# A change to a kernel

A Trainium2 kernel in Tile for eight cores. Each change is traced through the code before it is run; then its result is given, and at the end why.

## The reference

~~~python
import numpy as np
import jax
import jax.numpy as jnp
def _softmax(x, axis=-1):
    return jax.nn.softmax(x, axis=axis)
def _gelu(x):
    return jax.nn.gelu(x, approximate=True)
def _silu(x):
    return jax.nn.silu(x)
def _sigmoid(x):
    return jax.nn.sigmoid(x)
def _layernorm(x, axis=-1, eps=1e-05):
    m = jnp.mean(x, axis=axis, keepdims=True)
    v = jnp.var(x, axis=axis, keepdims=True)
    return (x - m) / jnp.sqrt(v + eps)
def _scatter_add(tgt, idx, src, axis=0):
    return tgt.at[idx].add(src)
def _segment_sum(src, seg, n):
    return jax.ops.segment_sum(src, seg, n)
kernel_name = 'mk_flamingo_gated_d1_seqx_r4_17a505'
def setup_float32(seed: int=0):
    np.random.seed(seed)
    _w = jnp.asarray
    def _rec_inputs():
        import jax
        import jax.numpy as jnp
        _rk = jax.random.key(0)
        x = 7.22e-05 + 1 * jax.random.normal(jax.random.fold_in(_rk, 1), (8, 112, 256), jnp.float32)
        _lenS = 112 - jax.random.randint(jax.random.fold_in(_rk, 7), (8,), 0, max(1, 112 // 4) + 1, jnp.int32)
        _lenS2 = 375 - jax.random.randint(jax.random.fold_in(_rk, 8), (8,), 0, max(1, 375 // 4) + 1, jnp.int32)
        _ctx_1024P = jax.random.normal(jax.random.fold_in(_rk, 11), (8, 16, 256), jnp.float32)
        _ctx_1024c = jax.random.dirichlet(jax.random.fold_in(_rk, 511), 0.3 * jnp.ones((16,), jnp.float32), (8, 375))
        _ctx_1024t = jnp.einsum('bsk,bkd->bsd', _ctx_1024c, _ctx_1024P)
        _ctx_1024t = _ctx_1024t * jax.lax.rsqrt(jnp.mean(jnp.square(_ctx_1024t)) + 1e-12) * 0.953939
        ctx_1024 = -4.77421e-07 + 0.031248 * (_ctx_1024t + 0.3 * jax.random.normal(jax.random.fold_in(_rk, 611), (8, 375, 256), jnp.float32))
        _g = jax.random.normal(jax.random.fold_in(_rk, 9001), (2, 1), jnp.float32)
        _g = jnp.sign(_g) * jnp.maximum(jnp.abs(_g), 1.0) + (_g == 0) * 1.0
        g_xattn = _g[0]
        g_ffn = _g[1]
        return (x, ctx_1024, g_xattn, g_ffn)
    x, ctx_1024, g_xattn, g_ffn = _rec_inputs()
    def _L0_xattn_setup():
        import jax, jax.numpy as jnp
        import numpy as np
        E, T, H, F = (8, 256, 256, 1024)
        key = jax.random.key(0)
        k1, k2, k3 = jax.random.split(key, 3)
        x = jax.random.normal(k1, (E, T, H), dtype=jnp.float32)
        w1 = jax.random.normal(k2, (E, F, H), dtype=jnp.float32) * (1.0 / np.sqrt(H))
        w2 = jax.random.normal(k3, (E, F, H), dtype=jnp.float32) * (1.0 / np.sqrt(F))
        return {'x': x, 'w1': w1, 'w2': w2}
    _L0_xattn_all = _L0_xattn_setup()
    _L0_xattn_in = {k: v for k, v in _L0_xattn_all.items() if k in ()}
    del _L0_xattn_all
    def _L0_ffn_setup():
        import jax, jax.numpy as jnp
        import numpy as np
        B, S, D, H, E = (4, 512, 256, 1024, 8)
        key = jax.random.key(0)
        ks = jax.random.split(key, 8)
        s_d = 1.0 / np.sqrt(D)
        s_h = 1.0 / np.sqrt(H)
        return {'x': jax.random.normal(ks[0], (B, S, D), dtype=jnp.float32), 'gate_w': jax.random.uniform(ks[1], (E, D), jnp.float32, -s_d, s_d), 'gate_b': jax.random.uniform(ks[2], (E,), jnp.float32, -s_d, s_d), 'w1': jax.random.uniform(ks[3], (E, H, D), jnp.float32, -s_d, s_d), 'b1': jax.random.uniform(ks[4], (E, H), jnp.float32, -s_d, s_d), 'w2': jax.random.uniform(ks[5], (E, D, H), jnp.float32, -s_h, s_h), 'b2': jax.random.uniform(ks[6], (E, D), jnp.float32, -s_h, s_h)}
    _L0_ffn_all = _L0_ffn_setup()
    _L0_ffn_in = {k: v for k, v in _L0_ffn_all.items() if k in ('gate_w', 'gate_b', 'w1', 'b1', 'w2', 'b2')}
    del _L0_ffn_all
    return {'x': x, 'ctx_1024': ctx_1024, 'g_xattn': g_xattn, 'g_ffn': g_ffn, 'L0_ffn_gate_w': _L0_ffn_in['gate_w'], 'L0_ffn_gate_b': _L0_ffn_in['gate_b'], 'L0_ffn_w1': _L0_ffn_in['w1'], 'L0_ffn_b1': _L0_ffn_in['b1'], 'L0_ffn_w2': _L0_ffn_in['w2'], 'L0_ffn_b2': _L0_ffn_in['b2']}
def reference_float32(x, ctx_1024, g_xattn, g_ffn, L0_ffn_gate_w, L0_ffn_gate_b, L0_ffn_w1, L0_ffn_b1, L0_ffn_w2, L0_ffn_b2):
    import jax
    import jax.numpy as jnp
    def _L0_xattn_ref(x, w1, w2):
        import jax, jax.numpy as jnp
        import numpy as np
        E, T, H, F = (8, 256, 256, 1024)
        h = jnp.einsum('eth,efh->etf', x, w1)
        g = jax.nn.gelu(h, approximate=True)
        out = jnp.einsum('etf,efh->eth', g, w2)
        return out
    def _L0_ffn_ref(x, gate_w, gate_b, w1, b1, w2, b2):
        import jax, jax.numpy as jnp
        import numpy as np
        B, S, D, H, E = (4, 512, 256, 1024, 8)
        b, s, d = x.shape
        xf = x.reshape(-1, d)
        logits = xf @ gate_w.T + gate_b
        top1 = jnp.argmax(logits, axis=-1)
        out = jnp.zeros_like(xf)
        n_experts = w1.shape[0]
        for e in range(n_experts):
            h = jax.nn.relu(xf @ w1[e].T + b1[e])
            y = h @ w2[e].T + b2[e]
            out = out + jnp.where((top1 == e)[:, None], y, jnp.zeros((), y.dtype))
        return out.reshape(b, s, d)
    x = x + jnp.tanh(g_xattn[0]) * _L0_xattn_ref(_layernorm(x, axis=-1), ctx_1024, ctx_1024)
    x = x + jnp.tanh(g_ffn[0]) * _L0_ffn_ref(_layernorm(x, axis=-1), L0_ffn_gate_w, L0_ffn_gate_b, L0_ffn_w1, L0_ffn_b1, L0_ffn_w2, L0_ffn_b2)
    return x
_drawn_inputs = setup_float32
def setup_float32(seed=0):
    import zlib
    import numpy as np
    out = dict(_drawn_inputs(seed))
    spreads = {}
    factors = {'L0_ffn_b1': 5.832, 'L0_ffn_b2': 4.603}
    for name, (base, spread) in spreads.items():
        noise = np.random.default_rng([zlib.crc32(name.encode()), seed]).standard_normal(out[name].shape)
        drawn = base * np.exp(spread * noise) if base else spread * noise
        out[name] = jnp.asarray(drawn.astype(out[name].dtype))
    for name, factor in factors.items():
        out[name] = (out[name] * factor).astype(out[name].dtype)
    return out
def setup_inputs():
    return {k: jnp.asarray(v).astype(jnp.bfloat16) for k, v in setup_float32(0).items()}
def reference(**inputs):
    out = reference_float32(**{k: v.astype(jnp.float32) for k, v in inputs.items()})
    return jax.tree.map(lambda v: v.astype(jnp.bfloat16), out)
~~~

## The kernel

This version passes the check below.

~~~python
from concourse import mybir
import concourse.bass as bass
AF = mybir.ActivationFunctionType
OP = mybir.AluOpType
AX = mybir.AxisListType
F32 = mybir.dt.float32
BF = mybir.dt.bfloat16
F16 = mybir.dt.float16
U32 = mybir.dt.uint32
GROUPS = [list(range(8))]
T, D, FC, H, E = 112, 256, 375, 1024, 8
SL = 16
EPS = 1e-5
def input_shard_spec():
    c = ("core_a", "core_b", "hbm")
    return {
        "x": (c, None, None),
        "ctx_1024": (c, None, None),
        "L0_ffn_w1": (c, None, None),
        "L0_ffn_b1": (c, None),
        "L0_ffn_w2": (c, None, None),
        "L0_ffn_b2": (c, None),
    }
def kernel(tc, ins, outs):
    nc = tc.nc
    V, A, P, PE = nc.vector, nc.scalar, nc.gpsimd, nc.tensor
    out = outs[0]
    NM = 3
    CAP = NM * SL
    with (
        tc.sbuf_pool(name="sb", bufs=1) as sb,
        tc.psum_pool(name="pt", bufs=2) as pt,
        tc.psum_pool(name="ps", bufs=1) as ps,
        tc.psum_pool(name="pb", bufs=4) as pb,
    ):
        x_sb = sb.tile([T, D], BF, name="x_sb")
        nc.sync.dma_start(out=x_sb[:], in_=ins["x"][0])
        ctx = sb.tile([125, 3, 264], BF, name="ctx")
        cv = ins["ctx_1024"][0].rearrange("(p c) d -> p c d", c=3)
        A.dma_start(out=ctx[0:112, :, 0:256], in_=cv[0:112])
        nc.sync.dma_start(out=ctx[112:125, :, 0:256], in_=cv[112:125])
        gw = sb.tile([E, D], BF, name="gw")
        nc.sync.dma_start(out=gw[:], in_=ins["L0_ffn_gate_w"][:, :])
        gg = sb.tile([128, 2], BF, name="gg")
        P.dma_start(out=gg[:, 0:1], in_=ins["g_xattn"][:].unsqueeze(0).to_broadcast([128, 1]))
        P.dma_start(out=gg[:, 1:2], in_=ins["g_ffn"][:].unsqueeze(0).to_broadcast([128, 1]))
        gb = sb.tile([T, E], BF, name="gb")
        P.dma_start(out=gb[:], in_=ins["L0_ffn_gate_b"][:].unsqueeze(0).to_broadcast([T, E]))
        w1 = sb.tile([128, 8, D], BF, name="w1")
        nc.sync.dma_start(out=w1[:], in_=ins["L0_ffn_w1"][0].rearrange("(c p) d -> p c d", p=128))
        w2 = sb.tile([128, 2, H], BF, name="w2")
        A.dma_start(out=w2[:], in_=ins["L0_ffn_w2"][0].rearrange("(k p) h -> p k h", p=128))
        b1r = sb.tile([8, 128], BF, name="b1r")
        nc.sync.dma_start(out=b1r[:], in_=ins["L0_ffn_b1"][0].rearrange("(c p) -> c p", p=128))
        b2r = sb.tile([1, D], BF, name="b2r")
        nc.sync.dma_start(out=b2r[:], in_=ins["L0_ffn_b2"][:, :])
        ident = sb.tile([128, 128], BF, name="ident")
        V.memset(ident[:], 0.0)
        P.affine_select(out=ident[:], in_=ident[:], compare_op=OP.not_equal, fill=1.0, base=0,
                        pattern=[[-1, 128]], channel_multiplier=1)
        ones = sb.tile([128, 128], BF, name="ones")
        V.memset(ones[:], 1.0)
        tri = sb.tile([T, T], BF, name="tri")
        P.affine_select(out=tri[:], in_=ones[0:T, 0:T], compare_op=OP.is_gt, fill=0.0, base=0,
                        pattern=[[1, T]], channel_multiplier=-1)
        io = sb.tile([T, NM, E, SL], F16, name="io")
        P.iota(io[:], pattern=[[SL, NM], [128, E], [1, SL]], base=0, channel_multiplier=0,
               allow_small_or_imprecise_dtypes=True)
        io8 = sb.tile([T, E], BF, name="io8")
        P.iota(io8[:], pattern=[[1, E]], base=0, channel_multiplier=0, allow_small_or_imprecise_dtypes=True)
        mhalf = sb.tile([T, 1], F32, name="mhalf")
        V.memset(mhalf[:], -0.5)
        tg = sb.tile([128, 2], F32, name="tg")
        A.activation(tg[:], gg[:], AF.Tanh)
        st1 = sb.tile([T, 6], F32, name="st1")
        V.bn_stats(st1[:], x_sb[:])
        mv1 = sb.tile([T, 2], F32, name="mv1")
        V.bn_aggr(mv1[:], st1[:])
        ve1 = sb.tile([T, 1], F32, name="ve1")
        V.tensor_scalar(ve1[:], mv1[:, 1:2], EPS, None, OP.add)
        rs1 = sb.tile([T, 1], F32, name="rs1")
        P.tensor_tensor(rs1[:], ve1[:], mhalf[:], OP.pow)
        z1 = sb.tile([T, D], BF, name="z1")
        V.tensor_scalar(z1[:], x_sb[:], mv1[:, 0:1], rs1[:], OP.subtract, OP.mult)
        ctxT = sb.tile([128, 2, 3, 125], BF, name="ctxT")
        tctx = pt.tile([128, 2, 3, 128], BF, name="tctx", tag="tp")
        for k in range(2):
            for c in range(3):
                PE.transpose(tctx[:, k, c, 0:125], ctx[:, c, k * 128 : k * 128 + 128], ident[0:125, 0:125])
        A.activation(ctxT[:, 0], tctx[:, 0, :, 0:125], AF.Copy)
        V.tensor_copy(ctxT[:, 1], tctx[:, 1, :, 0:125])
        z1T = sb.tile([128, 2, T], BF, name="z1T")
        tz = pt.tile([128, 2, T], BF, name="tz", tag="tp")
        for k in range(2):
            PE.transpose(tz[:, k, :], z1[:, k * 128 : k * 128 + 128], ident[0:T, 0:T])
        V.tensor_copy(z1T[:], tz[:])
        hp = pb.tile([125, 3, T], F32, name="hp", tag="b")
        for c in range(3):
            for k in range(2):
                PE.matmul(hp[:, c, :], ctxT[:, k, c, :], z1T[:, k, :], start=(k == 0), stop=(k == 1))
        g = sb.tile([125, 3, T], BF, name="g")
        A.activation(g[:], hp[:], AF.Gelu_apprx_tanh)
        xT = sb.tile([128, 2, T], BF, name="xT")
        tx = pt.tile([128, 2, T], BF, name="tx", tag="tp")
        for k in range(2):
            PE.transpose(tx[:, k, :], x_sb[:, k * 128 : k * 128 + 128], ident[0:T, 0:T])
        A.activation(xT[:], tx[:], AF.Copy)
        gwT = sb.tile([128, 2, E], BF, name="gwT")
        tgw = pt.tile([128, 2, E], BF, name="tgw", tag="tp")
        for k in range(2):
            PE.transpose(tgw[:, k, :], gw[:, k * 128 : k * 128 + 128], ident[0:E, 0:E])
        A.activation(gwT[:], tgw[:], AF.Copy)
        gsp = ps.tile([128, 5, E], F32, name="gsp", tag="s")
        for k in range(2):
            PE.matmul(gsp[0:T, 0, :], ones[:, 0:T], gwT[:, k, :], start=(k == 0), stop=(k == 1))
        for k in range(2):
            PE.matmul(gsp[0:T, 1, :], xT[:, k, :], gwT[:, k, :], start=(k == 0), stop=(k == 1))
        for c in range(3):
            for k in range(2):
                PE.matmul(gsp[0:125, 2 + c, :], ctxT[:, k, c, :], gwT[:, k, :], start=(k == 0), stop=(k == 1))
        A.activation(ctx[:, :, 256:264], gsp[0:125, 2:5, :], AF.Copy)
        gsn = sb.tile([T, E], F32, name="gsn")
        A.activation(gsn[:], gsp[0:T, 0, :], AF.Copy, scale=-1.0)
        xe = sb.tile([T, 264], F32, name="xe")
        A.activation(xe[:, 256:264], gsp[0:T, 1, :], AF.Copy)
        P.tensor_copy(xe[:, 0:256], x_sb[:])
        ap_ = pb.tile([T, 264], F32, name="ap_", tag="b")
        for c in range(3):
            PE.matmul(ap_[:], g[:, c, :], ctx[:, c, :], start=(c == 0), stop=(c == 2))
        xm = sb.tile([T, 264], F32, name="xm")
        V.scalar_tensor_tensor(xm[:], ap_[:], tg[0:T, 0:1], xe[:], OP.mult, OP.add)
        st2 = sb.tile([T, 6], F32, name="st2")
        V.bn_stats(st2[:], xm[:, 0:256])
        mv2 = sb.tile([T, 2], F32, name="mv2")
        V.bn_aggr(mv2[:], st2[:])
        ve2 = sb.tile([T, 1], F32, name="ve2")
        V.tensor_scalar(ve2[:], mv2[:, 1:2], EPS, None, OP.add)
        rs2 = sb.tile([T, 1], F32, name="rs2")
        P.tensor_tensor(rs2[:], ve2[:], mhalf[:], OP.pow)
        lc = sb.tile([T, E], F32, name="lc")
        V.scalar_tensor_tensor(lc[:], gsn[:], mv2[:, 0:1], xm[:, 256:264], OP.mult, OP.add)
        lg = sb.tile([T, E], F32, name="lg")
        V.scalar_tensor_tensor(lg[:], lc[:], rs2[:], gb[:], OP.mult, OP.add)
        z2 = sb.tile([T, D], BF, name="z2")
        V.tensor_scalar(z2[:], xm[:, 0:256], mv2[:, 0:1], rs2[:], OP.subtract, OP.mult)
        mx = sb.tile([T, 8], F32, name="mx")
        V.max(mx[:], lg[:])
        mi = sb.tile([T, 8], U32, name="mi")
        V.max_index(mi[:], mx[:], lg[:])
        ef = sb.tile([T, 1], F32, name="ef")
        V.tensor_copy(ef[:], mi[:, 0:1])
        oh = sb.tile([T, E], BF, name="oh")
        V.tensor_scalar(oh[:], io8[:], ef[:], None, OP.is_equal)
        pos = ps.tile([T, E], F32, name="pos", tag="s")
        PE.matmul(pos[:], tri[:], oh[:], start=True, stop=True)
        e128 = sb.tile([T, 1], F32, name="e128")
        V.tensor_scalar(e128[:], ef[:], 128.0, None, OP.mult)
        pj = sb.tile([T, E], F32, name="pj")
        pf = sb.tile([T, 1], F32, name="pf")
        V.scalar_tensor_tensor(pj[:], pos[:], 0.0, oh[:], OP.add, OP.mult, accum_out=pf[:])
        S = sb.tile([T, NM, E, SL], BF, name="S")
        V.tensor_scalar(S[:], io[:], pf[:], e128[:], OP.subtract, OP.is_equal)
        snd = sb.tile([128, E, 2, NM, SL], BF, name="snd")
        rcv = sb.tile([128, E, 2, NM, SL], BF, name="rcv")
        ysb = sb.tile([128, NM, D], BF, name="ysb")
        yr = sb.tile([128, NM, D], BF, name="yr")
        fin = sb.tile([T, D], BF, name="fin")
        every = sb.tile([T, 8, D], BF, name="every")
        for k in range(2):
            dp = pb.tile([128, NM, E, SL], F32, name="dp", tag="b")
            PE.matmul(dp[:], z2[:, k * 128 : k * 128 + 128], S[:], start=True, stop=True)
            if k == 0:
                A.activation(snd[:, :, 0].rearrange("p e m s -> p m e s"), dp[:], AF.Copy)
            else:
                V.tensor_copy(snd[:, :, 1].rearrange("p e m s -> p m e s"), dp[:])
        with tc.collective(replica_groups=GROUPS, shared_outs=[rcv[:], yr[:], every[:]], sems=NM + 2) as cc:
            inc = cc.remote_dma_broadcast_einops(rcv[:], snd[:], remote_sem=cc.sems[0], rearrange="R p S k m f -> S p R k m f")
            cc.wait_inc(cc.sems[0], inc, acquire=[rcv[:]])
            w1T = sb.tile([128, 2, H], BF, name="w1T")
            for k in range(2):
                tw = pt.tile([128, 8, 128], BF, name="tw", tag="tp")
                for c in range(8):
                    PE.transpose(tw[:, c, :], w1[:, c, k * 128 : k * 128 + 128], ident[:])
                for j in range(2):
                    (A.copy if j == 0 else V.tensor_copy)(w1T[:, k, j * 512 : j * 512 + 512], tw[:, 4 * j : 4 * j + 4, :])
            w2T = sb.tile([128, 8, D], BF, name="w2T")
            for q in range(2):
                tw = pt.tile([128, 4, D], BF, name="tw", tag="tp")
                for c in range(4):
                    for k in range(2):
                        cc_ = q * 4 + c
                        PE.transpose(tw[:, c, k * 128 : k * 128 + 128], w2[:, k, cc_ * 128 : cc_ * 128 + 128], ident[:])
                for j in range(2):
                    (A.copy if j == 0 else V.tensor_copy)(w2T[:, q * 4 + 2 * j : q * 4 + 2 * j + 2, :], tw[:, 2 * j : 2 * j + 2, :])
            b1T = sb.tile([128, 8], F32, name="b1T")
            tb = pt.tile([128, 8], BF, name="tb", tag="tp")
            PE.transpose(tb[:], b1r[:], ident[0:8, 0:8])
            A.copy(b1T[:], tb[:])
            ST = sb.tile([128, NM, T], BF, name="ST")
            tst = pt.tile([128, NM, T], BF, name="tst", tag="tp")
            for m in range(NM):
                PE.transpose(tst[:, m, :], S[:, m], ident[0:T, 0:T])
            A.copy(ST[:], tst[:])
            hT = sb.tile([128, 8, NM, E, SL], BF, name="hT")
            for c in range(8):
                fp = pb.tile([128, NM, E, SL], F32, name="fp", tag="b")
                for k in range(2):
                    PE.matmul(fp[:], w1T[:, k, c * 128 : c * 128 + 128], rcv[:, :, k].rearrange("p r m s -> p m r s"), start=(k == 0), stop=(k == 1))
                if c % 2 == 0:
                    A.activation(hT[:, c], fp[:], AF.Relu, bias=b1T[:, c : c + 1])
                else:
                    V.tensor_scalar(hT[:, c], fp[:], b1T[:, c : c + 1], 0.0, OP.add, OP.max)
            for m in range(NM):
                yp = pb.tile([128, D], F32, name="yp", tag="b")
                for c in range(8):
                    PE.matmul(yp[:], hT[:, c, m], w2T[:, c, :], start=(c == 0), stop=False)
                PE.matmul(yp[:], ones[0:1, 0:128], b2r[:], start=False, stop=True)
                if m % 2 == 0:
                    V.tensor_scalar(ysb[:, m, :], yp[:], tg[:, 1:2], None, OP.mult)
                else:
                    A.activation(ysb[:, m, :], yp[:], AF.Copy, scale=tg[:, 1:2])
                inc = cc.remote_dma_broadcast_einops(yr[:, m, :], ysb[:, m, :], remote_sem=cc.sems[1 + m],
                                                     rearrange="R (S a) d -> S (R a) d")
                cc.wait_inc(cc.sems[1 + m], inc, acquire=[yr[:, m, :]])
            op_ = pb.tile([T, D], F32, name="op_", tag="b")
            for m in range(NM):
                PE.matmul(op_[:], ST[:, m, :], yr[:, m, :], start=(m == 0), stop=(m == NM - 1))
            V.tensor_tensor(fin[:], op_[:], xm[:, 0:256], OP.add)
            inc = cc.remote_dma_broadcast_einops(every[:], fin[:], remote_sem=cc.sems[NM + 1], repeat="R p f -> S p R f")
            cc.wait_inc(cc.sems[NM + 1], inc, acquire=[every[:]])
        nc.sync.dma_start(out=out[:].rearrange("r p f -> p r f"), in_=every[:])
~~~

## The check

Each version is built for the chip and then run in the instruction-level simulator with its race detector on. The run must end, and the outputs must be finite and agree with the reference within bounds. A version can fail by a data race, a semaphore race, a deadlock, NaN or inf, wrong values, a read of memory that it has not written, or a refusal by the build. The simulator fills memory that was never written with NaN and refuses most reads of bytes that still belong to an earlier tile. Tile gives a tile its slot at its first write; tiles of one tag take their slots in the order in which the code first writes them, while other ready work may be reordered; a deadlock over slots is found when the kernel is built. The race detector takes semaphore waits and drains, with what follows from them, as order. Queue order serves between TensorE's matmuls and transposes, except in the row-tile case below; on another engine it does not order a compute instruction's write after an earlier compute instruction's read, whatever the distance. It also counts as data races, when nothing orders them, two engines on one PSUM bank and 32-partition quadrant, reads included; two matmuls from different row tiles of one tiling mode into one bank and quadrant; and two Pool instructions in which different Q7 cores both read or both write the same 16 partitions, the cores being counted from each operand's start partition. A wait on an engine's compute instruction covers its earlier compute instructions. Most reads of SBUF or PSUM bytes last written under another tensor's name are refused, padding included.

## Change 1, to the kernel above

~~~diff
--- before.py
+++ after.py
@@ -6,11 +6,12 @@
 F32 = mybir.dt.float32
 BF = mybir.dt.bfloat16
 F16 = mybir.dt.float16
-U32 = mybir.dt.uint32
 GROUPS = [list(range(8))]
-T, D, FC, H, E = 112, 256, 375, 1024, 8
+T, D, H, E = 112, 256, 1024, 8
 SL = 16
+NM = 3
 EPS = 1e-5
+BIG = 4096
 def input_shard_spec():
     c = ("core_a", "core_b", "hbm")
     return {
@@ -25,81 +26,91 @@
     nc = tc.nc
     V, A, P, PE = nc.vector, nc.scalar, nc.gpsimd, nc.tensor
     out = outs[0]
-    NM = 3
-    CAP = NM * SL
+    PIECES = [(0, 1), (1, 3)]
     with (
         tc.sbuf_pool(name="sb", bufs=1) as sb,
         tc.psum_pool(name="pt", bufs=2) as pt,
-        tc.psum_pool(name="ps", bufs=1) as ps,
-        tc.psum_pool(name="pb", bufs=4) as pb,
+        tc.psum_pool(name="px", bufs=1) as px,
+        tc.psum_pool(name="pb", bufs=3) as pb,
     ):
-        x_sb = sb.tile([T, D], BF, name="x_sb")
-        nc.sync.dma_start(out=x_sb[:], in_=ins["x"][0])
-        ctx = sb.tile([125, 3, 264], BF, name="ctx")
+        xz = sb.tile([T, 264], BF, name="xz")
+        V.memset(xz[:, D:264], 0.0)
+        x_sb = xz[:, 0:D]
+        nc.sync.dma_start(out=x_sb, in_=ins["x"][0])
+        ctx = sb.tile([125, 3, D], BF, name="ctx")
         cv = ins["ctx_1024"][0].rearrange("(p c) d -> p c d", c=3)
-        A.dma_start(out=ctx[0:112, :, 0:256], in_=cv[0:112])
-        nc.sync.dma_start(out=ctx[112:125, :, 0:256], in_=cv[112:125])
+        A.dma_start(out=ctx[0:112], in_=cv[0:112])
+        nc.sync.dma_start(out=ctx[112:125], in_=cv[112:125])
         gw = sb.tile([E, D], BF, name="gw")
         nc.sync.dma_start(out=gw[:], in_=ins["L0_ffn_gate_w"][:, :])
         gg = sb.tile([128, 2], BF, name="gg")
-        P.dma_start(out=gg[:, 0:1], in_=ins["g_xattn"][:].unsqueeze(0).to_broadcast([128, 1]))
-        P.dma_start(out=gg[:, 1:2], in_=ins["g_ffn"][:].unsqueeze(0).to_broadcast([128, 1]))
+        A.dma_start(out=gg[:, 0:1], in_=ins["g_xattn"][:].unsqueeze(0).to_broadcast([128, 1]))
+        A.dma_start(out=gg[:, 1:2], in_=ins["g_ffn"][:].unsqueeze(0).to_broadcast([128, 1]))
         gb = sb.tile([T, E], BF, name="gb")
-        P.dma_start(out=gb[:], in_=ins["L0_ffn_gate_b"][:].unsqueeze(0).to_broadcast([T, E]))
+        nc.sync.dma_start(out=gb[:], in_=ins["L0_ffn_gate_b"][:].unsqueeze(0).to_broadcast([T, E]))
         w1 = sb.tile([128, 8, D], BF, name="w1")
         nc.sync.dma_start(out=w1[:], in_=ins["L0_ffn_w1"][0].rearrange("(c p) d -> p c d", p=128))
-        w2 = sb.tile([128, 2, H], BF, name="w2")
-        A.dma_start(out=w2[:], in_=ins["L0_ffn_w2"][0].rearrange("(k p) h -> p k h", p=128))
         b1r = sb.tile([8, 128], BF, name="b1r")
         nc.sync.dma_start(out=b1r[:], in_=ins["L0_ffn_b1"][0].rearrange("(c p) -> c p", p=128))
         b2r = sb.tile([1, D], BF, name="b2r")
         nc.sync.dma_start(out=b2r[:], in_=ins["L0_ffn_b2"][:, :])
-        ident = sb.tile([128, 128], BF, name="ident")
-        V.memset(ident[:], 0.0)
-        P.affine_select(out=ident[:], in_=ident[:], compare_op=OP.not_equal, fill=1.0, base=0,
-                        pattern=[[-1, 128]], channel_multiplier=1)
+        w2 = sb.tile([128, 2, H], BF, name="w2")
+        nc.sync.dma_start(out=w2[:], in_=ins["L0_ffn_w2"][0].rearrange("(k p) h -> p k h", p=128))
         ones = sb.tile([128, 128], BF, name="ones")
         V.memset(ones[:], 1.0)
+        warm = sb.tile([128, 1], F32, name="warm")
+        A.activation(warm[:], ones[:, 0:1], AF.Gelu_apprx_tanh)
+        ident = sb.tile([128, 128], BF, name="ident")
+        P.affine_select(out=ident[:], in_=ones[:], compare_op=OP.is_equal, fill=0.0, base=0,
+                        pattern=[[-1, 128]], channel_multiplier=1)
+        st1 = sb.tile([T, 9], F32, name="st1")
+        V.memset(st1[:, 6:8], 0.0)
+        V.memset(st1[:, 8:9], EPS * D)
+        st2 = sb.tile([T, 9], F32, name="st2")
+        V.memset(st2[:, 6:8], 0.0)
+        V.memset(st2[:, 8:9], EPS * D)
+        mhalf = sb.tile([T, 1], F32, name="mhalf")
+        V.memset(mhalf[:], -0.5)
+        y = [px.tile([128, 512], F32, name=f"y{h}") for h in range(2)]
+        V.bn_stats(st1[:, 0:6], x_sb)
+        mv1 = sb.tile([T, 2], F32, name="mv1")
+        V.bn_aggr(mv1[:], st1[:])
+        rs1 = sb.tile([T, 1], F32, name="rs1")
+        P.tensor_tensor(rs1[:], mv1[:, 1:2], mhalf[:], OP.pow)
+        z1 = sb.tile([T, D], BF, name="z1")
+        V.tensor_scalar(z1[:], x_sb, mv1[:, 0:1], rs1[:], OP.subtract, OP.mult)
+        tg = sb.tile([128, 2], F32, name="tg")
+        ctxT = sb.tile([128, 2, 3, 125], BF, name="ctxT")
+        for k in range(2):
+            tctx = pt.tile([128, 3, 128], BF, name="tctx", tag="tp")
+            for c in range(3):
+                PE.transpose(tctx[:, c, 0:125], ctx[:, c, k * 128 : k * 128 + 128], ident[0:125, 0:125])
+            if k == 0:
+                A.activation(ctxT[:, 0], tctx[:, :, 0:125], AF.Copy)
+            else:
+                V.tensor_copy(ctxT[:, 1], tctx[:, :, 0:125])
+        A.activation(tg[:], gg[:], AF.Tanh)
+        z1T = sb.tile([128, 2, T], BF, name="z1T")
+        tz = pt.tile([128, 2, T], BF, name="tz", tag="tp")
+        for k in range(2):
+            PE.transpose(tz[:, k, :], z1[:, k * 128 : k * 128 + 128], ident[0:T, 0:T])
+        V.tensor_copy(z1T[:], tz[:])
+        g = sb.tile([125, 3, T], BF, name="g")
+        for c in range(3):
+            hp = pb.tile([125, T], F32, name="hp", tag="b")
+            for k in range(2):
+                PE.matmul(hp[:], ctxT[:, k, c, :], z1T[:, k, :], start=(k == 0), stop=(k == 1))
+            A.activation(g[:, c, :], hp[:], AF.Gelu_apprx_tanh)
         tri = sb.tile([T, T], BF, name="tri")
         P.affine_select(out=tri[:], in_=ones[0:T, 0:T], compare_op=OP.is_gt, fill=0.0, base=0,
                         pattern=[[1, T]], channel_multiplier=-1)
+        P.affine_select(out=tri[:], in_=tri[:], compare_op=OP.not_equal, fill=float(-BIG), base=0,
+                        pattern=[[1, T]], channel_multiplier=-1)
+        erow = sb.tile([1, E], BF, name="erow")
+        P.iota(erow[:], pattern=[[128, E]], base=BIG, channel_multiplier=0, allow_small_or_imprecise_dtypes=True)
         io = sb.tile([T, NM, E, SL], F16, name="io")
         P.iota(io[:], pattern=[[SL, NM], [128, E], [1, SL]], base=0, channel_multiplier=0,
                allow_small_or_imprecise_dtypes=True)
-        io8 = sb.tile([T, E], BF, name="io8")
-        P.iota(io8[:], pattern=[[1, E]], base=0, channel_multiplier=0, allow_small_or_imprecise_dtypes=True)
-        mhalf = sb.tile([T, 1], F32, name="mhalf")
-        V.memset(mhalf[:], -0.5)
-        tg = sb.tile([128, 2], F32, name="tg")
-        A.activation(tg[:], gg[:], AF.Tanh)
-        st1 = sb.tile([T, 6], F32, name="st1")
-        V.bn_stats(st1[:], x_sb[:])
-        mv1 = sb.tile([T, 2], F32, name="mv1")
-        V.bn_aggr(mv1[:], st1[:])
-        ve1 = sb.tile([T, 1], F32, name="ve1")
-        V.tensor_scalar(ve1[:], mv1[:, 1:2], EPS, None, OP.add)
-        rs1 = sb.tile([T, 1], F32, name="rs1")
-        P.tensor_tensor(rs1[:], ve1[:], mhalf[:], OP.pow)
-        z1 = sb.tile([T, D], BF, name="z1")
-        V.tensor_scalar(z1[:], x_sb[:], mv1[:, 0:1], rs1[:], OP.subtract, OP.mult)
-        ctxT = sb.tile([128, 2, 3, 125], BF, name="ctxT")
-        tctx = pt.tile([128, 2, 3, 128], BF, name="tctx", tag="tp")
-        for k in range(2):
-            for c in range(3):
-                PE.transpose(tctx[:, k, c, 0:125], ctx[:, c, k * 128 : k * 128 + 128], ident[0:125, 0:125])
-        A.activation(ctxT[:, 0], tctx[:, 0, :, 0:125], AF.Copy)
-        V.tensor_copy(ctxT[:, 1], tctx[:, 1, :, 0:125])
-        z1T = sb.tile([128, 2, T], BF, name="z1T")
-        tz = pt.tile([128, 2, T], BF, name="tz", tag="tp")
-        for k in range(2):
-            PE.transpose(tz[:, k, :], z1[:, k * 128 : k * 128 + 128], ident[0:T, 0:T])
-        V.tensor_copy(z1T[:], tz[:])
-        hp = pb.tile([125, 3, T], F32, name="hp", tag="b")
-        for c in range(3):
-            for k in range(2):
-                PE.matmul(hp[:, c, :], ctxT[:, k, c, :], z1T[:, k, :], start=(k == 0), stop=(k == 1))
-        g = sb.tile([125, 3, T], BF, name="g")
-        A.activation(g[:], hp[:], AF.Gelu_apprx_tanh)
         xT = sb.tile([128, 2, T], BF, name="xT")
         tx = pt.tile([128, 2, T], BF, name="tx", tag="tp")
         for k in range(2):
@@ -110,72 +121,71 @@
         for k in range(2):
             PE.transpose(tgw[:, k, :], gw[:, k * 128 : k * 128 + 128], ident[0:E, 0:E])
         A.activation(gwT[:], tgw[:], AF.Copy)
-        gsp = ps.tile([128, 5, E], F32, name="gsp", tag="s")
+        cs = sb.tile([125, 3, 264], BF, name="cs")
+        P.tensor_scalar(cs[:, :, 0:D], ctx[:], tg[0:125, 0:1], None, OP.mult)
+        gsp = pb.tile([128, 4, E], F32, name="gsp", tag="b")
         for k in range(2):
             PE.matmul(gsp[0:T, 0, :], ones[:, 0:T], gwT[:, k, :], start=(k == 0), stop=(k == 1))
-        for k in range(2):
-            PE.matmul(gsp[0:T, 1, :], xT[:, k, :], gwT[:, k, :], start=(k == 0), stop=(k == 1))
         for c in range(3):
             for k in range(2):
-                PE.matmul(gsp[0:125, 2 + c, :], ctxT[:, k, c, :], gwT[:, k, :], start=(k == 0), stop=(k == 1))
-        A.activation(ctx[:, :, 256:264], gsp[0:125, 2:5, :], AF.Copy)
+                PE.matmul(gsp[0:125, 1 + c, :], ctxT[:, k, c, :], gwT[:, k, :], start=(k == 0), stop=(k == 1))
+        A.activation(cs[:, :, D:264], gsp[0:125, 1:4, :], AF.Copy, scale=tg[0:125, 0:1])
         gsn = sb.tile([T, E], F32, name="gsn")
         A.activation(gsn[:], gsp[0:T, 0, :], AF.Copy, scale=-1.0)
-        xe = sb.tile([T, 264], F32, name="xe")
-        A.activation(xe[:, 256:264], gsp[0:T, 1, :], AF.Copy)
-        P.tensor_copy(xe[:, 0:256], x_sb[:])
-        ap_ = pb.tile([T, 264], F32, name="ap_", tag="b")
+        xm = px.tile([T, 264], F32, name="xm")
+        PE.matmul(xm[:], ident[0:T, 0:T], xz[:], start=True, stop=False, skip_group_check=True)
+        for k in range(2):
+            PE.matmul(xm[:, D:264], xT[:, k, :], gwT[:, k, :], start=False, stop=False, skip_group_check=True)
         for c in range(3):
-            PE.matmul(ap_[:], g[:, c, :], ctx[:, c, :], start=(c == 0), stop=(c == 2))
-        xm = sb.tile([T, 264], F32, name="xm")
-        V.scalar_tensor_tensor(xm[:], ap_[:], tg[0:T, 0:1], xe[:], OP.mult, OP.add)
-        st2 = sb.tile([T, 6], F32, name="st2")
-        V.bn_stats(st2[:], xm[:, 0:256])
+            PE.matmul(xm[:], g[:, c, :], cs[:, c, :], start=False, stop=(c == 2), skip_group_check=True)
+        V.bn_stats(st2[:, 0:6], xm[:, 0:D])
         mv2 = sb.tile([T, 2], F32, name="mv2")
         V.bn_aggr(mv2[:], st2[:])
-        ve2 = sb.tile([T, 1], F32, name="ve2")
-        V.tensor_scalar(ve2[:], mv2[:, 1:2], EPS, None, OP.add)
         rs2 = sb.tile([T, 1], F32, name="rs2")
-        P.tensor_tensor(rs2[:], ve2[:], mhalf[:], OP.pow)
+        P.tensor_tensor(rs2[:], mv2[:, 1:2], mhalf[:], OP.pow)
         lc = sb.tile([T, E], F32, name="lc")
-        V.scalar_tensor_tensor(lc[:], gsn[:], mv2[:, 0:1], xm[:, 256:264], OP.mult, OP.add)
+        V.scalar_tensor_tensor(lc[:], gsn[:], mv2[:, 0:1], xm[:, D:264], OP.mult, OP.add)
         lg = sb.tile([T, E], F32, name="lg")
         V.scalar_tensor_tensor(lg[:], lc[:], rs2[:], gb[:], OP.mult, OP.add)
+        mx = sb.tile([T, 1], F32, name="mx")
+        V.tensor_reduce(mx[:], lg[:], AX.X, OP.max)
+        oh = sb.tile([T, E], BF, name="oh")
+        V.tensor_scalar(oh[:], lg[:], mx[:], None, OP.is_equal)
+        nm2 = sb.tile([T, 1], F32, name="nm2")
+        V.tensor_scalar(nm2[:], mv2[:, 0:1], rs2[:], -1.0, OP.mult, OP.mult)
         z2 = sb.tile([T, D], BF, name="z2")
-        V.tensor_scalar(z2[:], xm[:, 0:256], mv2[:, 0:1], rs2[:], OP.subtract, OP.mult)
-        mx = sb.tile([T, 8], F32, name="mx")
-        V.max(mx[:], lg[:])
-        mi = sb.tile([T, 8], U32, name="mi")
-        V.max_index(mi[:], mx[:], lg[:])
-        ef = sb.tile([T, 1], F32, name="ef")
-        V.tensor_copy(ef[:], mi[:, 0:1])
-        oh = sb.tile([T, E], BF, name="oh")
-        V.tensor_scalar(oh[:], io8[:], ef[:], None, OP.is_equal)
-        pos = ps.tile([T, E], F32, name="pos", tag="s")
-        PE.matmul(pos[:], tri[:], oh[:], start=True, stop=True)
-        e128 = sb.tile([T, 1], F32, name="e128")
-        V.tensor_scalar(e128[:], ef[:], 128.0, None, OP.mult)
-        pj = sb.tile([T, E], F32, name="pj")
-        pf = sb.tile([T, 1], F32, name="pf")
-        V.scalar_tensor_tensor(pj[:], pos[:], 0.0, oh[:], OP.add, OP.mult, accum_out=pf[:])
+        A.activation(z2[:], xm[:, 0:D], AF.Identity, bias=nm2[:], scale=rs2[:])
+        pos = pb.tile([T, E], F32, name="pos", tag="b")
+        PE.matmul(pos[:], ones[0:1, 0:T], erow[:], start=True, stop=False)
+        PE.matmul(pos[:], tri[:], oh[:], start=False, stop=True)
+        tgt = sb.tile([T, 1], F32, name="tgt")
+        V.tensor_reduce(tgt[:], pos[:], AX.X, OP.min)
         S = sb.tile([T, NM, E, SL], BF, name="S")
-        V.tensor_scalar(S[:], io[:], pf[:], e128[:], OP.subtract, OP.is_equal)
-        snd = sb.tile([128, E, 2, NM, SL], BF, name="snd")
-        rcv = sb.tile([128, E, 2, NM, SL], BF, name="rcv")
-        ysb = sb.tile([128, NM, D], BF, name="ysb")
-        yr = sb.tile([128, NM, D], BF, name="yr")
-        fin = sb.tile([T, D], BF, name="fin")
-        every = sb.tile([T, 8, D], BF, name="every")
-        for k in range(2):
-            dp = pb.tile([128, NM, E, SL], F32, name="dp", tag="b")
-            PE.matmul(dp[:], z2[:, k * 128 : k * 128 + 128], S[:], start=True, stop=True)
-            if k == 0:
-                A.activation(snd[:, :, 0].rearrange("p e m s -> p m e s"), dp[:], AF.Copy)
-            else:
-                V.tensor_copy(snd[:, :, 1].rearrange("p e m s -> p m e s"), dp[:])
-        with tc.collective(replica_groups=GROUPS, shared_outs=[rcv[:], yr[:], every[:]], sems=NM + 2) as cc:
-            inc = cc.remote_dma_broadcast_einops(rcv[:], snd[:], remote_sem=cc.sems[0], rearrange="R p S k m f -> S p R k m f")
-            cc.wait_inc(cc.sems[0], inc, acquire=[rcv[:]])
+        snd, rcv = [], []
+        for i, (a, b) in enumerate(PIECES):
+            n = b - a
+            V.tensor_scalar(S[:, a:b], io[:, a:b], tgt[:], None, OP.is_equal)
+            dp = pb.tile([128, 2, n, E, SL], F32, name=f"dp{i}", tag="b")
+            s_ = sb.tile([128, E, 2, n, SL], BF, name=f"snd{i}")
+            rcv.append(sb.tile([128, E, 2, n, SL], BF, name=f"rcv{i}"))
+            snd.append(s_)
+            for k in range(2):
+                PE.matmul(dp[:, k], z2[:, k * 128 : k * 128 + 128], S[:, a:b], start=True, stop=True)
+            for k in range(2):
+                o = s_[:, :, k].rearrange("p e m s -> p m e s")
+                if k == 0:
+                    A.activation(o, dp[:, k], AF.Copy)
+                else:
+                    V.tensor_copy(o, dp[:, k])
+        ysb = [sb.tile([128, NM, 128], BF, name=f"ysb{h}") for h in range(2)]
+        yr = [sb.tile([128, NM, 128], BF, name=f"yr{h}") for h in range(2)]
+        fin = [sb.tile([T, 128], BF, name=f"fin{h}") for h in range(2)]
+        every = [sb.tile([T, 8, 128], BF, name=f"every{h}") for h in range(2)]
+        with tc.collective(replica_groups=GROUPS, shared_outs=[t[:] for t in rcv + yr + every], sems=6) as cc:
+            for i in range(2):
+                inc = cc.remote_dma_broadcast_einops(rcv[i][:], snd[i][:], remote_sem=cc.sems[i],
+                                                     rearrange="R p S k m f -> S p R k m f")
+                cc.wait_inc(cc.sems[i], inc, acquire=[rcv[i][:]])
             w1T = sb.tile([128, 2, H], BF, name="w1T")
             for k in range(2):
                 tw = pt.tile([128, 8, 128], BF, name="tw", tag="tp")
@@ -183,49 +193,57 @@
                     PE.transpose(tw[:, c, :], w1[:, c, k * 128 : k * 128 + 128], ident[:])
                 for j in range(2):
                     (A.copy if j == 0 else V.tensor_copy)(w1T[:, k, j * 512 : j * 512 + 512], tw[:, 4 * j : 4 * j + 4, :])
+            b1T = sb.tile([128, 8], F32, name="b1T")
+            tb = pt.tile([128, 8], BF, name="tb", tag="tp")
+            PE.transpose(tb[:], b1r[:], ident[0:8, 0:8])
+            A.copy(b1T[:], tb[:])
             w2T = sb.tile([128, 8, D], BF, name="w2T")
             for q in range(2):
                 tw = pt.tile([128, 4, D], BF, name="tw", tag="tp")
                 for c in range(4):
                     for k in range(2):
-                        cc_ = q * 4 + c
-                        PE.transpose(tw[:, c, k * 128 : k * 128 + 128], w2[:, k, cc_ * 128 : cc_ * 128 + 128], ident[:])
+                        o = (q * 4 + c) * 128
+                        PE.transpose(tw[:, c, k * 128 : k * 128 + 128], w2[:, k, o : o + 128], ident[:])
                 for j in range(2):
                     (A.copy if j == 0 else V.tensor_copy)(w2T[:, q * 4 + 2 * j : q * 4 + 2 * j + 2, :], tw[:, 2 * j : 2 * j + 2, :])
-            b1T = sb.tile([128, 8], F32, name="b1T")
-            tb = pt.tile([128, 8], BF, name="tb", tag="tp")
-            PE.transpose(tb[:], b1r[:], ident[0:8, 0:8])
-            A.copy(b1T[:], tb[:])
             ST = sb.tile([128, NM, T], BF, name="ST")
             tst = pt.tile([128, NM, T], BF, name="tst", tag="tp")
             for m in range(NM):
                 PE.transpose(tst[:, m, :], S[:, m], ident[0:T, 0:T])
             A.copy(ST[:], tst[:])
-            hT = sb.tile([128, 8, NM, E, SL], BF, name="hT")
-            for c in range(8):
-                fp = pb.tile([128, NM, E, SL], F32, name="fp", tag="b")
-                for k in range(2):
-                    PE.matmul(fp[:], w1T[:, k, c * 128 : c * 128 + 128], rcv[:, :, k].rearrange("p r m s -> p m r s"), start=(k == 0), stop=(k == 1))
-                if c % 2 == 0:
-                    A.activation(hT[:, c], fp[:], AF.Relu, bias=b1T[:, c : c + 1])
-                else:
-                    V.tensor_scalar(hT[:, c], fp[:], b1T[:, c : c + 1], 0.0, OP.add, OP.max)
-            for m in range(NM):
-                yp = pb.tile([128, D], F32, name="yp", tag="b")
+            for h in range(2):
+                PE.matmul(y[h][:, 0 : NM * 128].rearrange("p (m d) -> p m d", m=NM), ones[0:1, :],
+                          b2r[:, h * 128 : h * 128 + 128].unsqueeze(1).to_broadcast([1, NM, 128]),
+                          start=True, stop=False, skip_group_check=True)
+            hT = sb.tile([128, 8, NM * 128], BF, name="hT")
+            for i, (a, b) in enumerate(PIECES):
+                n = b - a
                 for c in range(8):
-                    PE.matmul(yp[:], hT[:, c, m], w2T[:, c, :], start=(c == 0), stop=False)
-                PE.matmul(yp[:], ones[0:1, 0:128], b2r[:], start=False, stop=True)
-                if m % 2 == 0:
-                    V.tensor_scalar(ysb[:, m, :], yp[:], tg[:, 1:2], None, OP.mult)
-                else:
-                    A.activation(ysb[:, m, :], yp[:], AF.Copy, scale=tg[:, 1:2])
-                inc = cc.remote_dma_broadcast_einops(yr[:, m, :], ysb[:, m, :], remote_sem=cc.sems[1 + m],
-                                                     rearrange="R (S a) d -> S (R a) d")
-                cc.wait_inc(cc.sems[1 + m], inc, acquire=[yr[:, m, :]])
-            op_ = pb.tile([T, D], F32, name="op_", tag="b")
-            for m in range(NM):
-                PE.matmul(op_[:], ST[:, m, :], yr[:, m, :], start=(m == 0), stop=(m == NM - 1))
-            V.tensor_tensor(fin[:], op_[:], xm[:, 0:256], OP.add)
-            inc = cc.remote_dma_broadcast_einops(every[:], fin[:], remote_sem=cc.sems[NM + 1], repeat="R p f -> S p R f")
-            cc.wait_inc(cc.sems[NM + 1], inc, acquire=[every[:]])
-        nc.sync.dma_start(out=out[:].rearrange("r p f -> p r f"), in_=every[:])
+                    fp = pb.tile([128, n, E, SL], F32, name=f"fp{i}", tag="b")
+                    for k in range(2):
+                        PE.matmul(fp[:], w1T[:, k, c * 128 : c * 128 + 128], rcv[i][:, :, k].rearrange("p r m s -> p m r s"),
+                                  start=(k == 0), stop=(k == 1))
+                    o = hT[:, c, a * 128 : b * 128]
+                    if c % 2 == 0:
+                        A.activation(o, fp[:], AF.Relu, bias=b1T[:, c : c + 1])
+                    else:
+                        V.tensor_scalar(o, fp[:], b1T[:, c : c + 1], 0.0, OP.add, OP.max)
+            for h in range(2):
+                for m in range(NM):
+                    for c in range(8):
+                        PE.matmul(y[h][:, m * 128 : m * 128 + 128], hT[:, c, m * 128 : m * 128 + 128],
+                                  w2T[:, c, h * 128 : h * 128 + 128], start=False, stop=(c == 7), skip_group_check=True)
+                A.activation(ysb[h][:, 0:2], y[h][:, 0:256], AF.Copy, scale=tg[:, 1:2])
+                V.tensor_scalar(ysb[h][:, 2:3], y[h][:, 256:384], tg[:, 1:2], None, OP.mult)
+                inc = cc.remote_dma_broadcast_einops(yr[h][:], ysb[h][:], remote_sem=cc.sems[2 + h],
+                                                     rearrange="R (S a) m d -> S (R a) m d")
+                cc.wait_inc(cc.sems[2 + h], inc, acquire=[yr[h][:]])
+            for h in range(2):
+                for m in range(NM):
+                    PE.matmul(xm[:, h * 128 : h * 128 + 128], ST[:, m, :], yr[h][:, m, :], start=False, stop=(m == NM - 1),
+                              skip_group_check=True)
+                A.copy(fin[h][:], xm[:, h * 128 : h * 128 + 128])
+                inc = cc.remote_dma_broadcast_einops(every[h][:], fin[h][:], remote_sem=cc.sems[4 + h], repeat="R p f -> S p R f")
+                cc.wait_inc(cc.sems[4 + h], inc, acquire=[every[h][:]])
+        for h in range(2):
+            nc.sync.dma_start(out=out[:, :, h * 128 : h * 128 + 128].rearrange("r p f -> p r f"), in_=every[h][:])
~~~

### Trace

1. Inventory in diff order.
 - Header: `U32` and `FC` go; `NM` moves to module level; `BIG` is new.
 - Pools: `ps` goes, `px` (1 buf) holds `y0`, `y1`, `xm`; `pb` drops from 4 to 3 bufs; `PIECES = [(0,1),(1,3)]`.
 - Loads: `xz` [112,264] with a zeroed tail; `ctx` loses its 8 extra columns; the `gg` and `gb` DMAs leave Pool; `w2` moves to sync.
 - Constants: one-step `ident`, `warm`, 9-wide `st1`/`st2`, a diagonal in `tri`, `erow`.
 - Gate and residual: `cs` is scaled by tanh(g); `xm` accumulates in PSUM.
 - Routing: `tensor_reduce` max, `is_equal`, and a min over `pos` give `tgt`; `z2` moves to ScalarE.
 - Dispatch: `snd`, `rcv`, `dp` in two pieces. Results: `ysb`, `yr`, `fin`, `every` in two column halves; 6 semaphores.
 - Output: two DMAs.

2. PSUM space. The largest `pt` tile is `tw` [128,8,128] bf16 = 2048 B, one bank, two bufs. `px` has three tags of one bank each: `y` 512 fp32 = 2048 B, `xm` 1056 B. The largest `pb` tile is `dp1`, 2·2·8·16·4 = 2048 B, three bufs. The sum is 2+3+3 = 8 banks, exactly the eight in the PSUM page of the Trainium skill.

3. Slots of tag `b` with three bufs. First writes run hp0, hp1, hp2, gsp, pos, dp0, dp1, fp0 ×8, fp1 ×8. gsp needs hp0 freed by its gelu; pos needs hp1; dp0 needs hp2; dp1 needs gsp, freed by two ScalarE copies that need only `tg`. The first fp needs pos, freed by the min. No release waits on a later tile of the tag. For `tp`, each tile is freed by copies that depend on nothing later. No cycle.

4. Does the ninth column upset the statistics? `V.bn_stats(st1[:, 0:6], x_sb)` fills two triples; memsets write 6:8 = 0 and 8:9 = `EPS * D`. All nine are written before `bn_aggr`. With triples of count, mean and summed square deviation, the third adds 0 to the count and 256·eps to the sum, so the variance becomes var+eps. Even if a zero-count triple were ignored, a missing 1e-5 against variances near 1 would be invisible. Finite either way.

5. Masks. `ident` keeps `ones` where p−j equals 0, otherwise 0. `tri` first keeps 1 where t−p > 0, then the in-place select puts −4096 where t = p. Both Pool operations start at partition 0, so each core touches its own rows. −4096 is exact in bf16, and so are the `erow` values 4096+128e up to 4992 (spacing 32).

6. Routing by hand. `pos` = 4096 + 128e + earlier tokens of e − 4096·oh. For a token with e=3 and 5 earlier ones, the chosen column is 384+5 = 389; the others are at least 4096. The largest chosen value is 896+111 = 1007, so min picks the chosen column. `io` = 16m+128e+s has 389 at m=0, s=5, e=3. Its maximum of 943 is exact in fp16. A rank of 48 or more matches nothing, as before. `oh` compares `lg` with its own maximum in fp32, so at least one column hits; only an exact fp32 tie would hit two.

7. Accumulation in `xm`. The first matmul, `ident` × `xz` with `start=True`, covers all 264 columns of 112 rows; `xz[:, D:264]` is written by memset and the rest by DMA. Later ones use `start=False`. The PSUM page says the bits stay set until another `first_mm` in that bank and quadrant, and `xm` owns its bank. Thus `xT·gwT` adds to columns 256:264, the three `g·cs` products add to all, and the closing `ST·yr` adds to 0:256. Result: x + tanh·attention + gathered expert output. The gate columns equal (x + tanh·attention)·gw, because `cs[:, :, D:264]` is scaled by the same `tg`.

8. `cs` writers: Pool writes 0:256 from SBUF operands, ScalarE writes 256:264 from PSUM. All 264 columns are covered before PE reads them. Pool touches no PSUM.

9. Does a reader collide with PE or another engine on one bank? `z2` on ScalarE and `lc` on VectorE both read `xm`; `dp[:, 0]` and `dp[:, 1]` are read by two engines; so is `y[h]`; and `A.copy(fin[0][:], ...)` reads `xm` while PE continues with h=1. Tile serialises any same-bank pair of two engines within one tensor, so these cost time but are ordered.

10. `dp` uses `start=True` twice in one bank. The second clears the bits of the first but not its data, and nothing accumulates afterwards. The groups in `gsp` finish one by one, so they are safe too.

11. `y` groups. The K=1 bias matmul with `start=True` covers columns 0:384, then 24 matmuls per h with `start=False` add. Trip m=0 adds 8 products to columns 0:128, trip m=2 to 256:384. No further `start=True` enters the bank. The K=1 and K=128 matmuls are not different row tiles of one mode, so queue order serves. The same holds for `pos` (K=1, then K=112).

12. Shapes. `o = hT[:, c, a * 128 : b * 128]` is [128, 128n] while `fp` is [128,n,8,16]: equal counts, different rank. Is that refused? The passing kernel copies [128,4,128] into `w1T[:, k, ...]` of 512 columns on both engines. That shows such copies are taken; for `tensor_scalar` and `activation` it remains an inference. The piece order (m, r, s) gives column m·128+r·16+s, which is what `hT[:, c, m * 128 : ...]` reads.

13. Other operands. `lc` has one PSUM tensor, `xm`, and SBUF `gsn`. `z2` takes fp32 [112,1] bias and scale: rs·x − mean·rs, correct. The argument order of `tensor_reduce(out, in, AX.X, op)` is not shown elsewhere.

14. Communication. Semaphores 0,1 serve the pieces, 2,3 `yr`, 4,5 `every`; each has one send and one wait. Every core issues them in the same order, so even a blocking wait lets each earlier send leave first. Partition r·16+s of `ysb` goes to core r at block R, and `ST` rows are (e,s), which matches. `rcv`, `yr` and `every` are filled whole by eight senders before the acquire. The output DMAs write disjoint columns.

15. Removed code: `ef`, `io8`, `e128` and `xe` have no remaining readers. `tg` is written after the context copies and before its readers in `cs`, `gsp` and `ysb`.

16. Weighing. The riskiest access is the reuse of `xm` as a live accumulator across the collective; it closes because `xm` is alone in its bank and only its first matmul has `start=True`. What remains open is small: builder acceptance of mixed ranks and the `tensor_reduce` argument order. The forecast is a pass.

Verdict before the run: it passes the check (chance of passing: 80 in 100).

### Result

The version passed the check.

## Why change 1 passed

A near version gave wrong values:

~~~text
AssertionError: relative error 7.196027e-01 > 2e-2
assert 0.7196026863713274 < 0.02
~~~

From that version to this one:

~~~diff
--- before.py
+++ after.py
@@ -34,6 +34,8 @@
         tc.psum_pool(name="pb", bufs=3) as pb,
     ):
-        x_sb = sb.tile([T, D], BF, name="x_sb")
-        nc.sync.dma_start(out=x_sb[:], in_=ins["x"][0])
+        xz = sb.tile([T, 264], BF, name="xz")
+        V.memset(xz[:, D:264], 0.0)
+        x_sb = xz[:, 0:D]
+        nc.sync.dma_start(out=x_sb, in_=ins["x"][0])
         ctx = sb.tile([125, 3, D], BF, name="ctx")
         cv = ins["ctx_1024"][0].rearrange("(p c) d -> p c d", c=3)
@@ -71,5 +73,5 @@
         V.memset(mhalf[:], -0.5)
         y = [px.tile([128, 512], F32, name=f"y{h}") for h in range(2)]
-        V.bn_stats(st1[:, 0:6], x_sb[:])
+        V.bn_stats(st1[:, 0:6], x_sb)
         mv1 = sb.tile([T, 2], F32, name="mv1")
         V.bn_aggr(mv1[:], st1[:])
@@ -77,5 +79,5 @@
         P.tensor_tensor(rs1[:], mv1[:, 1:2], mhalf[:], OP.pow)
         z1 = sb.tile([T, D], BF, name="z1")
-        V.tensor_scalar(z1[:], x_sb[:], mv1[:, 0:1], rs1[:], OP.subtract, OP.mult)
+        V.tensor_scalar(z1[:], x_sb, mv1[:, 0:1], rs1[:], OP.subtract, OP.mult)
         tg = sb.tile([128, 2], F32, name="tg")
         ctxT = sb.tile([128, 2, 3, 125], BF, name="ctxT")
@@ -132,7 +134,7 @@
         A.activation(gsn[:], gsp[0:T, 0, :], AF.Copy, scale=-1.0)
         xm = px.tile([T, 264], F32, name="xm")
-        PE.matmul(xm[:, 0:D], ident[0:T, 0:T], x_sb[:], start=True, stop=False, skip_group_check=True)
-        for k in range(2):
-            PE.matmul(xm[:, D:264], xT[:, k, :], gwT[:, k, :], start=(k == 0), stop=False, skip_group_check=True)
+        PE.matmul(xm[:], ident[0:T, 0:T], xz[:], start=True, stop=False, skip_group_check=True)
+        for k in range(2):
+            PE.matmul(xm[:, D:264], xT[:, k, :], gwT[:, k, :], start=False, stop=False, skip_group_check=True)
         for c in range(3):
             PE.matmul(xm[:], g[:, c, :], cs[:, c, :], start=False, stop=(c == 2), skip_group_check=True)
~~~

The fragile place is `xm`, a PSUM tile accumulated in pieces. In this version, of the matmuls into `xm`, only `PE.matmul(xm[:], ident[0:T, 0:T], xz[:], start=True, ...)` carries `start=True`. It covers all 264 columns of 112 rows, so every later matmul with `start=False` adds: gate logits to columns 256:264, the three `g·cs` products to all, `ST·yr` to 0:256. `V.memset(xz[:, D:264], 0.0)` makes the gate columns start at zero.

The near version started the bank twice. It put x into `xm[:, 0:D]` with `start=True`, then issued the gate matmul into `xm[:, D:264]` with `start=(k == 0)`. Both regions lie in one 2 KiB bank: 264 fp32 are 1056 bytes. By the PSUM page of the Trainium skill, the second start clears the written-bits of the whole bank in the quadrants it touches, not the data. The first `g·cs` matmul with `start=False` then finds columns 0:256 clear and overwrites x; the other two add to it. The residual x is lost from the statistics, `z2` and the output, which agrees with the finite 0.7196 against 0.02. The message gives only the error; the rule is the skill page's.

In the kernel before the change, x came in through `xe` on VectorE, and `ap_` held one group in its bank.

On a chip. No chip run of this version is shown, and a pass in the simulator leaves that open.

The trace in hindsight. The forecast was right. Step 7 decided it: it placed the only `start=True` of `xm` on the full 264-column matmul and named the whole-bank clearing that the near version suffers. Its words "112 rows" and 264 columns recount correctly, as do the eight banks of step 2 and the 389 and 943 of step 6. The pass settles the doubts left in steps 12 and 13: the build takes `hT[:, c, a * 128 : b * 128]` against the four-dimensional `fp`, and the printed argument order of `tensor_reduce`. Step 4 rested on an assumed layout of the `bn_stats` triples; the pass shows only that the values stay within the bound.

To carry over. When separate sums are merged into one PSUM tile, list every matmul with `start=True` in that 2 KiB bank and quadrant: a second one, on other columns, makes the next `start=False` matmul into the columns of a sum still being built overwrite that sum.
